# A change to a kernel

A Trainium2 kernel in Tile for eight cores. Each change is traced through the code before it is run; then its result is given, and at the end why.

## The inputs

From the reference program:

~~~python
kernel_name = 'mk_adj_resnorm_d2_adj_512_ea45e1'
~~~

The reference program's inputs, by name, type and shape, before any split over the cores:

~~~text
x: bfloat16 [3327, 512]
adj: bfloat16 [3327, 3327]
L0_gnn_W: bfloat16 [4, 512, 128]
L0_gnn_b: bfloat16 [4, 128]
L0_gnn_a_self: bfloat16 [4, 128]
L0_gnn_a_neigh: bfloat16 [4, 128]
L1_gnn_W_sa: bfloat16 [512, 512]
L1_gnn_a_sa: bfloat16 [1, 1024]
L1_gnn_W_gcnb: bfloat16 [512, 512]
L1_gnn_b_gcnb: bfloat16 [512]
L1_gnn_Wa: bfloat16 [1, 1024]
L1_gnn_ba: bfloat16 [1]
L1_gnn_Wb: bfloat16 [1, 1024]
L1_gnn_bb: bfloat16 [1]
~~~

## The kernel

This version passes the check below.

~~~python
from concourse import mybir
import concourse.bass as bass
from concourse.expressions import smin
from concourse.masks import make_identity
BF = mybir.dt.bfloat16
F32 = mybir.dt.float32
ALU = mybir.AluOpType
AF = mybir.ActivationFunctionType
ET = mybir.EngineType
GROUPS = [list(range(8))]
D = 512
H = 4
NR = 416
NJ = [128, 128, 128, 32]
OFF = [0, 128, 288, 256]
POOL_SLOTS = {0, 2, 4, 6, 9, 12, 14, 17, 19, 22}
def ti(s):
    return 3 * (s % 8) + s // 8 if s < 24 else s
def input_shard_spec():
    return {}
def kernel(tc, ins, outs):
    nc = tc.nc
    with tc.manual_schedule(engines={ET.PE, ET.Activation, ET.DVE, ET.Pool, ET.SP}):
        body(tc, nc, ins, outs[0])
def body(tc, nc, ins, out):
    x, adj = ins["x"], ins["adj"]
    pid = nc.partition_id()
    q0 = pid * 128
    ra = pid * 16 + 3072
    rb = smin(pid * 16 + 3200, 3311)
    ctx = []
    def open_pool(**k):
        p = tc.tile_pool(**k)
        ctx.append(p)
        return p.__enter__()
    cst = open_pool(name="cst", bufs=1)
    pp = open_pool(name="psum", bufs=8, space=bass.MemoryType.PSUM)
    work = open_pool(name="work", bufs=2)
    ppool = open_pool(name="ppool", bufs=10)
    def bank(dt=F32):
        return pp.tile([128, 512 if dt == F32 else 1024], dt, name="bank", tag="bank")
    W0 = cst.tile([128, H, 4, 128], BF, name="W0")
    nc.scalar.dma_start(out=W0[:], in_=ins["L0_gnn_W"][:, :, :].rearrange("h (p c) o -> p h c o", c=4))
    sm = cst.tile([8, 128], BF, name="sm")
    brow = cst.tile([1, 2, D], BF, name="brow")
    Xo = cst.tile([128, 4, D], BF, name="Xo")
    nc.vector.memset(Xo[:, 3, :], 0.0)
    xm = x[0:3072, :].rearrange("(j q) f -> q j f", j=3)
    am = adj[0:3072, :].rearrange("(j q) f -> q j f", j=3)
    nc.sync.dma_start(out=sm[0:4, :], in_=ins["L0_gnn_a_self"][:, :])
    nc.scalar.dma_start(out=sm[4:8, :], in_=ins["L0_gnn_a_neigh"][:, :])
    nc.sync.dma_start(out=Xo[:, 0:3, :], in_=xm[bass.ds(q0, 128), :, :])
    nc.sync.dma_start(out=Xo[0:16, 3, :], in_=x[bass.ds(ra, 16), :])
    nc.sync.dma_start(out=Xo[16:32, 3, :], in_=x[bass.ds(rb, 16), :])
    Ac = [cst.tile([128, 3, 1024 if cc < 3 else 256], BF, name=f"Ac{cc}", tag=f"big{cc}") for cc in range(4)]
    A3 = cst.tile([128, 3328], BF, name="A3")
    nc.vector.memset(A3[:], 0.0)
    def load_a(eng, cc):
        lo, w = 1024 * cc, (1024 if cc < 3 else 255)
        eng.dma_start(out=Ac[cc][:, :, 0:w], in_=am[bass.ds(q0, 128), :, lo:lo + w])
    load_a(nc.sync, 0)
    nc.sync.dma_start(out=A3[0:16, 0:3327], in_=adj[bass.ds(ra, 16), :])
    nc.sync.dma_start(out=A3[16:32, 0:3327], in_=adj[bass.ds(rb, 16), :])
    nc.scalar.dma_start(out=brow[:, 0, :], in_=ins["L0_gnn_b"][:, :].rearrange("(a h) o -> a (h o)", a=1))
    ident = cst.tile([128, 128], BF, name="ident")
    make_identity(nc, ident[:])
    ones = cst.tile([128, 128], BF, name="ones")
    nc.vector.memset(ones[:], 1.0)
    warm = cst.tile([128, D], BF, name="warm")
    nc.vector.memset(warm[:], 0.0)
    bw = bank()
    def filler(k, n=512):
        for _ in range(k):
            nc.tensor.matmul(bw[:, 0:n], lhsT=warm[:, 0:128], rhs=warm[:, 0:n], start=True, stop=True)
    filler(12)
    mhalf = cst.tile([128, 1], F32, name="mhalf")
    nc.vector.memset(mhalf[:], -0.5)
    town = cst.tile([128, 4, H], F32, name="town")
    nc.vector.memset(town[:], 0.0)
    sown = cst.tile([128, 4, H], F32, name="sown")
    nc.vector.memset(sown[:], 0.0)
    A25 = cst.tile([128, 4, 128], BF, name="A25")
    nc.gpsimd.memset(A25[:], 0.0)
    def arow(s, j):
        if s == 25:
            return A25[:, j, :]
        if j == 3:
            return A3[:, 128 * s:128 * s + 128]
        return Ac[s // 8][:, j, 128 * (s % 8):128 * (s % 8) + 128]
    aT = cst.tile([128, 8], BF, name="aT")
    b = bank(BF)
    nc.tensor.transpose(b[:, 0:8], sm[:], ident[:8, :8])
    nc.vector.tensor_copy(aT[:], b[:, 0:8])
    def wT(src, dst, engs):
        for h2 in range(2):
            b = bank(BF)
            for hi in range(2):
                for c in range(4):
                    nc.tensor.transpose(b[:, 512 * hi + 128 * c:512 * hi + 128 * c + 128], src(c, 2 * h2 + hi), ident[:])
            dv = dst[:, 2 * h2:2 * h2 + 2, :].rearrange("p a b -> p (a b)")
            if engs[h2] == 0:
                nc.vector.tensor_copy(dv, b[:])
            else:
                nc.scalar.copy(dv, b[:])
    W0T = cst.tile([128, 4, D], BF, name="W0T", tag="WT")
    wT(lambda c, h: W0[:, h, c, :], W0T, (0, 1))
    XT = cst.tile([128, 4, NR], BF, name="XT", tag="XT")
    for c2 in range(2):
        b = bank(BF)
        bv = b[:].rearrange("p (c n) -> p c n", c=2)
        for ci in range(2):
            for j in range(4):
                nc.tensor.transpose(bv[:, ci, OFF[j]:OFF[j] + NJ[j]], Xo[:, j, (2 * c2 + ci):D:4], ident[:, :NJ[j]])
        if c2 == 0:
            nc.vector.tensor_copy(XT[:, 0:2, :], bv[:, :, 0:NR])
        else:
            nc.scalar.copy(XT[:, 2:4, :], bv[:, :, 0:NR])
    filler(2, 384)
    b = bank()
    Wa = cst.tile([128, 4, 8], BF, name="Wa")
    bv = b[:, 0:32].rearrange("p (c k) -> p c k", c=4)
    for h in range(H):
        for c in range(4):
            nc.tensor.matmul(bv[:, c, h:8:4], lhsT=W0T[:, h, 128 * c:128 * c + 128], rhs=aT[:, h:8:4], start=True, stop=True)
    nc.vector.tensor_copy(Wa[:], bv)
    tall = cst.tile([128, 26, H], F32, name="tall")
    FA = [cst.tile([128, 8 if j < 3 else 2, 516], BF, name=f"FA{j}", tag=f"fa{j}") for j in range(4)]
    AT = cst.tile([128, 26, NR], BF, name="AT")
    abank = {}
    def build_mm(s0):
        b = bank(BF)
        bv = b[:].rearrange("p (c n) -> p c n", c=2)
        for si in range(2):
            for j in range(4):
                nc.tensor.transpose(bv[:, si, OFF[j]:OFF[j] + NJ[j]], arow(s0 + si, j), ident[:, :NJ[j]])
        abank[s0] = bv
    def build_ev(s0, eng):
        if eng == 0:
            nc.vector.tensor_copy(AT[:, s0:s0 + 2, :], abank[s0][:, :, 0:NR])
        else:
            nc.scalar.copy(AT[:, s0:s0 + 2, :], abank[s0][:, :, 0:NR])
    filler(2, 384)
    with tc.collective(replica_groups=GROUPS, shared_outs=[tall[:]] + [f[:] for f in FA], sems=5) as cc:
        sem = cc.sems
        b = bank()
        for j in range(4):
            for c in range(4):
                nc.tensor.matmul(b[:NJ[j], 8 * j:8 * j + 8], lhsT=XT[:, c, OFF[j]:OFF[j] + NJ[j]], rhs=Wa[:, c, :],
                                 start=c == 0, stop=c == 3)
        nc.vector.tensor_copy(town[:, 0:3, :], b[:, 0:24].rearrange("p (j h) -> p j h", h=8)[:, :, 4:8])
        nc.vector.tensor_copy(town[0:32, 3, :], b[0:32, 28:32])
        nc.vector.memset(Ac[1][0:1, 0, 0:2], 0.0)
        inc = cc.remote_dma_broadcast_einops(
            tall[:, 0:24, :].rearrange("p (r j) h -> p r (j h)", j=3), town[:, 0:3, :].rearrange("p j h -> p (j h)"),
            remote_sem=sem[0], repeat="R p f -> S p R f")
        inc += cc.remote_dma_broadcast_einops(tall[:, 24, :], town[0:16, 3, :], remote_sem=sem[0], repeat="R p f -> S (R p) f")
        inc += cc.remote_dma_broadcast_einops(tall[:, 25, :], town[16:32, 3, :], remote_sem=sem[0], repeat="R p f -> S (R p) f")
        nc.vector.tensor_copy(sown[:, 0:3, :], b[:, 0:24].rearrange("p (j h) -> p j h", h=8)[:, :, 0:4])
        nc.vector.tensor_copy(sown[0:32, 3, :], b[0:32, 24:28])
        wown = cst.tile([128, 4, H], F32, name="wown")
        nc.scalar.activation(wown[:], town[:], AF.Exp)
        u = cst.tile([128, H, NR], BF, name="u", tag="u")
        sB = cst.tile([128, NR], F32, name="sB", tag="sB")
        def own_s(h):
            b = bank()
            for c in range(4):
                nc.tensor.matmul(b[:, 0:NR], lhsT=Wa[:, c, h:h + 1].to_broadcast([128, 128]), rhs=XT[:, c, :], start=c == 0, stop=c == 3)
            if h < 3:
                nc.scalar.activation(u[:, h, :], b[:, 0:NR], AF.Exp, scale=0.8)
            else:
                nc.vector.tensor_copy(sB[:], b[:, 0:NR])
        finc = {}
        fbank = {}
        def feats_mm(j):
            n = NJ[j]
            b = bank()
            for c in range(4):
                nc.tensor.matmul(b[:n, :], lhsT=XT[:, c, OFF[j]:OFF[j] + n], rhs=W0[:, :, c, :], start=c == 0, stop=False)
            nc.tensor.matmul(b[:n, :], lhsT=ones[0:1, 0:n], rhs=brow[:, 0, :], start=False, stop=True)
            fbank[j] = b
        def feats(j):
            n = NJ[j]
            b = fbank[j]
            f = cst.tile([128, H, 129], BF, name=f"fo{j}", tag=f"fo{j}")
            nc.vector.tensor_tensor(f[:n, :, 0:128], b[:n, :].rearrange("p (h o) -> p h o", h=H),
                                    wown[:n, j, :].unsqueeze(2).to_broadcast([n, H, 128]), ALU.mult)
            nc.vector.tensor_copy(f[:n, :, 128:129], wown[:n, j, :].unsqueeze(2))
            fs = f[:].rearrange("p h o -> p (h o)")
            if j < 3:
                finc[j] = cc.remote_dma_broadcast_einops(FA[j][:], fs, remote_sem=sem[1 + j], repeat="R p f -> S p R f")
            else:
                i0 = cc.remote_dma_broadcast_einops(FA[3][:, 0, :], fs[0:16], remote_sem=sem[4], repeat="R p f -> S (R p) f")
                i0 += cc.remote_dma_broadcast_einops(FA[3][:, 1, :], fs[16:32], remote_sem=sem[4], repeat="R p f -> S (R p) f")
                finc[3] = i0
        own_s(0)
        build_mm(0)
        build_ev(0, 0)
        own_s(1)
        own_s(2)
        own_s(3)
        load_a(nc.sync, 1)
        load_a(nc.sync, 2)
        load_a(nc.sync, 3)
        build_mm(2)
        build_ev(2, 0)
        feats_mm(0)
        build_mm(4)
        feats_mm(1)
        build_mm(6)
        feats_mm(2)
        feats_mm(3)
        cc.wait_inc(sem[0], inc, acquire=[tall[:]])
        nt8 = cst.tile([128, 26, H], F32, name="nt8")
        nc.vector.tensor_scalar(nt8[:], tall[:], -0.8, None, ALU.mult)
        v = cst.tile([128, 26, H], F32, name="v")
        nc.scalar.activation(v[:], nt8[:], AF.Exp)
        feats(0)
        build_ev(4, 1)
        build_ev(6, 1)
        nc.gpsimd.tensor_copy(A25[:, 0:3, 0:112], Ac[3][:, :, 128:240])
        nc.gpsimd.tensor_copy(A25[:, 0:3, 113:128], Ac[3][:, :, 240:255])
        nc.gpsimd.tensor_copy(A25[0:32, 3, 0:112], A3[0:32, 3200:3312])
        nc.gpsimd.tensor_copy(A25[0:32, 3, 113:128], A3[0:32, 3312:3327])
        acc = [bank() for _ in range(4)]
        accR = bank()
        def aslice(jn, h):
            q = 4 * jn + h
            return acc[q // 3], 129 * (q % 3)
        pend = []
        done = [0, 0]
        def flush():
            for (P, f) in pend:
                for h in range(H):
                    nc.tensor.matmul(accR[32 * h:32 * h + 32, 0:129], lhsT=P[:, h, OFF[3]:OFF[3] + 32], rhs=f[:, 129 * h:129 * h + 129],
                                     start=done[1] == 0, stop=done[1] == 25, tile_position=(0, 32 * h), skip_group_check=True)
                done[1] += 1
            pend.clear()
        def mm(s, P):
            f = FA[s // 8][:, s % 8, :]
            for jn in range(3):
                for h in range(H):
                    a, o = aslice(jn, h)
                    nc.tensor.matmul(a[:, o:o + 129], lhsT=P[:, h, OFF[jn]:OFF[jn] + 128], rhs=f[:, 129 * h:129 * h + 129],
                                     start=(done[0] == 0 and o == 0), stop=done[0] == 25, skip_group_check=True)
            done[0] += 1
            pend.append((P, f))
            if done[0] % 5 == 0 or done[0] == 26:
                flush()
        Ps, Pts, rrs = {}, {}, {}
        due = []
        WsT = cst.tile([128, 4, D], BF, name="WsT", tag="WT")
        aT1 = cst.tile([128, 24], BF, name="aT1")
        V = cst.tile([128, 4, 2], BF, name="V")
        def act_r(i):
            rrs[i] = work.tile([128, NR], F32, name="rr", bufs=3)
            nc.scalar.activation(rrs[i][:], sB[:], AF.Relu, bias=tall[:, ti(i), 3:4])
        def mask(i):
            P = ppool.tile([128, H, NR], BF, name="P", tag="P")
            eng = nc.gpsimd if i in POOL_SLOTS else nc.vector
            eng.tensor_tensor(P[:], Pts.pop(i)[:], AT[:, i, :].unsqueeze(1).to_broadcast([128, H, NR]), ALU.mult)
            Ps[i] = P
            due.append((i + (4 if i in POOL_SLOTS else 1), i))
            due.sort()
        def step(i):
            if i % 2 == 0 and i + 8 < 26:
                build_mm(i + 8)
            Pts[i] = work.tile([128, H, NR], BF, name="Pt", tag="Pt", bufs=4)
            if i + 1 < 26:
                act_r(i + 1)
            nc.scalar.activation(Pts[i][:, 3, :], rrs.pop(i)[:], AF.Exp, scale=0.8, bias=nt8[:, ti(i), 3:4])
            if i % 2 == 1 and i + 7 < 26:
                build_ev(i + 7, 1)
            for h in range(3):
                nc.vector.tensor_scalar(Pts[i][:, h, :], u[:, h, :], v[:, ti(i), h:h + 1], None, ALU.max)
            if i > 0:
                mask(i - 1)
            if i in (1, 2, 3):
                feats(i)
            for _ in range(2):
                if i >= 5 and due and due[0][0] <= i - 1:
                    s_ = due.pop(0)[1]
                    mm(s_, Ps.pop(s_))
            if i == 14:
                b = bank(BF)
                nc.tensor.transpose(b[:, 0:24], sm1[:], ident[:24, :24])
                nc.scalar.copy(aT1[:], b[:, 0:24])
                wT(lambda c, o: Wsa[:, c, 128 * o:128 * o + 128], WsT, (1, 1))
            if i == 19:
                b = bank()
                bv = b[:, 0:8].rearrange("p (c k) -> p c k", c=4)
                for c in range(4):
                    for oc in range(4):
                        nc.tensor.matmul(bv[:, c, :], lhsT=WsT[:, oc, 128 * c:128 * c + 128], rhs=aT1[:, oc:8:4], start=oc == 0, stop=oc == 3)
                nc.scalar.copy(V[:], bv)
        act_r(0)
        for i in range(4):
            step(i)
        for j in range(4):
            cc.wait_inc(sem[1 + j], finc[j], acquire=[FA[j][:]])
    Wsa = cst.tile([128, 4, D], BF, name="Wsa")
    nc.vector.memset(Wsa[0:1, 0, 0:2], 0.0)
    nc.sync.dma_start(out=Wsa[:], in_=ins["L1_gnn_W_sa"][:, :].rearrange("(c p) f -> p c f", p=128))
    Wg = cst.tile([128, 4, D], BF, name="Wg")
    nc.sync.dma_start(out=Wg[:], in_=ins["L1_gnn_W_gcnb"][:, :].rearrange("(c p) f -> p c f", p=128))
    sm1 = cst.tile([24, 128], BF, name="sm1")
    nc.sync.dma_start(out=sm1[0:8, :], in_=ins["L1_gnn_a_sa"][:, :].rearrange("a (c p) -> (a c) p", p=128))
    nc.sync.dma_start(out=sm1[8:16, :], in_=ins["L1_gnn_Wa"][:, :].rearrange("a (c p) -> (a c) p", p=128))
    nc.sync.dma_start(out=sm1[16:24, :], in_=ins["L1_gnn_Wb"][:, :].rearrange("a (c p) -> (a c) p", p=128))
    nc.sync.dma_start(out=brow[:, 1, :], in_=ins["L1_gnn_b_gcnb"][:].rearrange("(a f) -> a f", a=1))
    bab = cst.tile([1, 2], BF, name="bab")
    nc.sync.dma_start(out=bab[:, 0:1], in_=ins["L1_gnn_ba"][:].rearrange("(a f) -> a f", a=1))
    nc.sync.dma_start(out=bab[:, 1:2], in_=ins["L1_gnn_bb"][:].rearrange("(a f) -> a f", a=1))
    for i in range(4, 26):
        step(i)
    mask(25)
    for _, s in due:
        mm(s, Ps.pop(s))
    def ln_a(y, n, eps):
        st = work.tile([128, 6], F32, name="st")
        nc.vector.bn_stats(st[:n, :], y)
        return st, y, n, eps
    def ln_b(q):
        st, y, n, eps = q
        mv = work.tile([128, 2], F32, name="mv", bufs=3)
        nc.vector.bn_aggr(mv[:n, :], st[:n, :])
        ve = work.tile([128, 1], F32, name="ve")
        nc.vector.tensor_scalar(ve[:n, :], mv[:n, 1:2], eps, None, ALU.add)
        rstd = work.tile([128, 1], F32, name="rstd", bufs=3)
        nc.gpsimd.tensor_tensor(rstd[:n, :], ve[:n, :], mhalf[:n, :], ALU.pow)
        return y, n, mv, rstd
    def ln_c(q, dst):
        y, n, mv, rstd = q
        nc.vector.tensor_scalar(dst, y, mv[:n, 0:1], rstd[:n, :], ALU.subtract, ALU.mult)
    def layernorm(y, n, dst, eps):
        ln_c(ln_b(ln_a(y, n, eps)), dst)
    at = cst.tile([128, 4, D], BF, name="at")
    def norm(j):
        rz = work.tile([128, H], F32, name="rz", bufs=4)
        if j < 3:
            for h in range(H):
                a, o = aslice(j, h)
                nc.vector.reciprocal(rz[:, h:h + 1], a[:, o + 128:o + 129])
            for h in range(H):
                a, o = aslice(j, h)
                nc.scalar.activation(at[:, j, 128 * h:128 * h + 128], a[:, o:o + 128], AF.Relu, scale=rz[:, h:h + 1])
        else:
            nc.vector.reciprocal(rz[:, 0:1], accR[:, 128:129])
            for h in range(H):
                nc.scalar.activation(at[0:32, 3, 128 * h:128 * h + 128], accR[32 * h:32 * h + 32, 0:128], AF.Relu,
                                     scale=rz[32 * h:32 * h + 32, 0:1])
    x1 = cst.tile([128, 4, D], BF, name="x1")
    nc.gpsimd.memset(x1[:, 3, :], 0.0)
    x1T = cst.tile([128, 4, NR], BF, name="x1T", tag="XT")
    XA = [cst.tile([128, 8 if j < 3 else 2, D], BF, name=f"XA{j}", tag=f"big{j}") for j in range(4)]
    sro = cst.tile([128, 4], F32, name="sro")
    nc.gpsimd.memset(sro[:], 0.0)
    sra = cst.tile([128, 26], F32, name="sra")
    with tc.collective(replica_groups=GROUPS, shared_outs=[sra[:]] + [t[:] for t in XA], sems=5) as cc:
        sem = cc.sems
        xinc = {}
        def send_x(j):
            if j < 3:
                xinc[j] = cc.remote_dma_broadcast_einops(XA[j][:], x1[:, j, :], remote_sem=sem[1 + j], repeat="R p f -> S p R f")
            else:
                i0 = cc.remote_dma_broadcast_einops(XA[3][:, 0, :], x1[0:16, 3, :], remote_sem=sem[4], repeat="R p f -> S (R p) f")
                i0 += cc.remote_dma_broadcast_einops(XA[3][:, 1, :], x1[16:32, 3, :], remote_sem=sem[4], repeat="R p f -> S (R p) f")
                xinc[3] = i0
        bsr = bank()
        ys = {}
        def y_bn(j):
            n = NJ[j]
            y = work.tile([128, D], BF, name="y", bufs=3)
            nc.vector.tensor_tensor(y[:n, :], at[:n, j, :], Xo[:n, j, :], ALU.add)
            ys[j] = ln_a(y[:n, :], n, 1e-5)
        def x_fin(j):
            n = NJ[j]
            ln_c(ys.pop(j), x1[:n, j, :])
            if j < 2:
                send_x(j)
        def x_t(j):
            n = NJ[j]
            b = bank(BF)
            bv = b[:, 0:512].rearrange("p (c n) -> p c n", c=4)
            for c in range(4):
                nc.tensor.transpose(bv[:, c, 0:n], x1[:, j, 128 * c:128 * c + 128], ident[:, :n])
            nc.scalar.copy(x1T[:, :, OFF[j]:OFF[j] + n], bv[:, :, 0:n])
            for c in range(4):
                nc.tensor.matmul(bsr[:n, j:j + 1], lhsT=x1T[:, c, OFF[j]:OFF[j] + n], rhs=V[:, c, 1:2], start=c == 0, stop=c == 3)
        norm(0)
        norm(1)
        y_bn(0)
        ys[0] = ln_b(ys[0])
        norm(2)
        y_bn(1)
        x_fin(0)
        ys[1] = ln_b(ys[1])
        norm(3)
        x_t(0)
        y_bn(2)
        x_fin(1)
        ys[2] = ln_b(ys[2])
        x_t(1)
        y_bn(3)
        x_fin(2)
        ys[3] = ln_b(ys[3])
        x_t(2)
        x_fin(3)
        x_t(3)
        nc.vector.tensor_copy(sro[:, 0:3], bsr[:, 0:3])
        nc.vector.tensor_copy(sro[0:32, 3:4], bsr[0:32, 3:4])
        inc = cc.remote_dma_broadcast_einops(sra[:, 0:24].rearrange("p (r j) -> p r j", j=3), sro[:, 0:3], remote_sem=sem[0], repeat="R p f -> S p R f")
        inc += cc.remote_dma_broadcast_einops(sra[:, 24:25], sro[0:16, 3:4], remote_sem=sem[0], repeat="R p f -> S (R p) f")
        inc += cc.remote_dma_broadcast_einops(sra[:, 25:26], sro[16:32, 3:4], remote_sem=sem[0], repeat="R p f -> S (R p) f")
        send_x(2)
        send_x(3)
        cc.wait_inc(sem[0], inc, acquire=[sra[:]])
        for j in range(4):
            cc.wait_inc(sem[1 + j], xinc[j], acquire=[XA[j][:]])
    slB = cst.tile([128, NR], F32, name="slB", tag="sB")
    b = bank()
    for c in range(4):
        nc.tensor.matmul(b[:, 0:NR], lhsT=V[:, c, 0:1].to_broadcast([128, 128]), rhs=x1T[:, c, :], start=c == 0, stop=c == 3)
    nc.scalar.copy(slB[:], b[:, 0:NR])
    x1d = cst.tile([128, 4, D], BF, name="x1d")
    nc.vector.tensor_scalar(x1d[:, 0:3, :], x1[:, 0:3, :], 2.0, None, ALU.mult)
    nc.vector.tensor_scalar(x1d[0:32, 3, :], x1[0:32, 3, :], 2.0, None, ALU.mult)
    esum = cst.tile([128, NR], F32, name="esum")
    nc.gpsimd.memset(esum[:], 0.0)
    nsr = cst.tile([128, 2, 26], F32, name="nsr")
    nc.vector.tensor_scalar(nsr[:, 0, :], sra[:], -1.0, None, ALU.mult)
    nc.vector.tensor_scalar(nsr[:, 1, :], sra[:], -0.01, None, ALU.mult)
    CH = ((0, 288, (0, 1, 3)), (288, NR, (2,)))
    es = []
    def egroup(g):
        s0, ns = 4 * g, min(4, 26 - 4 * g)
        Eq = ppool.tile([128, H, NR], BF, name="Eq", tag="P")
        E1 = work.tile([128, H, NR], BF, name="E1", tag="Pt", bufs=4)
        E2 = work.tile([128, H, NR], BF, name="E2", tag="Pt", bufs=4)
        for k in range(ns):
            s = s0 + k
            nc.scalar.activation(E1[:, k, :], slB[:], AF.Exp, scale=-1.0, bias=nsr[:, 0, ti(s):ti(s) + 1])
            nc.scalar.activation(E2[:, k, :], slB[:], AF.Exp, scale=-0.01, bias=nsr[:, 1, ti(s):ti(s) + 1])
        nc.vector.tensor_tensor(E1[:, 0:ns, :], E1[:, 0:ns, :], E2[:, 0:ns, :], ALU.min)
        nc.vector.tensor_tensor(Eq[:, 0:ns, :], E1[:, 0:ns, :], AT[:, s0:s0 + ns, :], ALU.mult)
        for k in range(ns):
            nc.gpsimd.tensor_tensor(esum[:], esum[:], Eq[:, k, :], ALU.add)
            es.append(Eq[:, k, :])
    def xcol(s, c):
        return XA[s // 8][:, s % 8, 128 * c:128 * c + 128]
    tsT = cst.tile([128, 4, NR], BF, name="tsT", tag="u")
    uT = cst.tile([128, 4, NR], BF, name="uT")
    ab = cst.tile([128, 4, 2], F32, name="ab")
    gb = cst.tile([128, 4, D], BF, name="gb")
    rden = cst.tile([128, 4], F32, name="rden")
    ox = [None] * 4
    def gates(j):
        n = NJ[j]
        ns = slice(OFF[j], OFF[j] + n)
        b = bank()
        for c in range(4):
            nc.tensor.matmul(b[:n, 0:2], lhsT=tsT[:, c, ns], rhs=aT1[:, 8 + c:24:8], start=c == 0, stop=False)
        for c in range(4):
            nc.tensor.matmul(b[:n, 0:2], lhsT=x1T[:, c, ns], rhs=aT1[:, 12 + c:24:8], start=False, stop=False)
        nc.tensor.matmul(b[:n, 0:2], lhsT=ones[0:1, 0:n], rhs=bab[:], start=False, stop=True)
        nc.scalar.activation(ab[:n, j, :], b[:n, 0:2], AF.Tanh, scale=0.5)
        nc.vector.tensor_scalar(ab[:n, j, :], ab[:n, j, :], 0.5, 0.5, ALU.mult, ALU.add)
        g = bank()
        for c in range(4):
            nc.tensor.matmul(g[:n, :], lhsT=tsT[:, c, ns], rhs=Wg[:, c, :], start=c == 0, stop=False)
        nc.tensor.matmul(g[:n, :], lhsT=ones[0:1, 0:n], rhs=brow[:, 1, :], start=False, stop=True)
        nc.scalar.activation(gb[:n, j, :], g[:n, :], AF.Copy, scale=ab[:n, j, 1:2])
    def den(j):
        n = NJ[j]
        b = bank()
        nc.tensor.matmul(b[:n, 0:1], lhsT=esb[:, OFF[j]:OFF[j] + n], rhs=ones[:, 0:1], start=True, stop=True)
        nc.vector.tensor_scalar(rden[:n, j:j + 1], b[:n, 0:1], 1e-5, None, ALU.add)
        nc.vector.reciprocal(rden[:n, j:j + 1], rden[:n, j:j + 1])
        nc.vector.tensor_tensor(rden[:n, j:j + 1], rden[:n, j:j + 1], ab[:n, j, 0:1], ALU.mult)
    def out_rows(j):
        n = NJ[j]
        hh = bank()
        for c in range(4):
            nc.tensor.matmul(hh[:n, :], lhsT=uT[:, c, OFF[j]:OFF[j] + n], rhs=Wsa[:, c, :], start=c == 0, stop=c == 3)
        z = work.tile([128, D], F32, name="z")
        nc.vector.scalar_tensor_tensor(z[:n, :], hh[:n, :], rden[:n, j:j + 1], gb[:n, j, :], ALU.mult, ALU.add)
        sg = work.tile([128, D], BF, name="sg")
        nc.scalar.activation(sg[:n, :], z[:n, :], AF.Tanh, scale=0.5)
        y = work.tile([128, D], BF, name="y", bufs=3)
        nc.vector.tensor_tensor(y[:n, :], sg[:n, :], x1d[:n, j, :], ALU.add)
        o = cst.tile([128, D], BF, name=f"ox{j}", tag=f"fo{j}")
        layernorm(y[:n, :], n, o[:n, :], 4e-5)
        ox[j] = o
    def agg(lo, hi, rhs, slots, accs):
        for s in slots:
            for c in range(4):
                nc.tensor.matmul(accs[c][:, 0:hi - lo], lhsT=xcol(s, c), rhs=rhs(s)[:, lo:hi], start=s == 0, stop=s == 25)
    def evac(dst, lo, hi, accs, engs):
        for c in range(4):
            if engs[c] == 0:
                nc.vector.tensor_copy(dst[:, c, lo:hi], accs[c][:, 0:hi - lo])
            else:
                nc.scalar.copy(dst[:, c, lo:hi], accs[c][:, 0:hi - lo])
    at_rhs = lambda s: AT[:, s, :]
    e_rhs = lambda s: es[s]
    accT = [bank() for _ in range(4)]
    agg(0, 288, at_rhs, range(26), accT)
    for g in range(4):
        egroup(g)
    evac(tsT, 0, 288, accT, (0, 0, 0, 0))
    for g in range(4, 7):
        egroup(g)
    esb = cst.tile([128, NR], BF, name="esb")
    nc.gpsimd.tensor_copy(esb[:], esum[:])
    accE = [bank() for _ in range(4)]
    agg(0, 288, e_rhs, range(26), accE)
    evac(uT, 0, 288, accE, (0, 1, 0, 1))
    for j in (0, 1, 3):
        gates(j)
    for j in range(4):
        if j != 2:
            den(j)
    OA = [cst.tile([128, 8 if j < 3 else 2, D], BF, name=f"OA{j}", tag=f"fa{j}") for j in range(4)]
    om = out[0:3072, :].rearrange("(j r p) f -> j p r f", r=8, j=3, p=128)
    with tc.collective(replica_groups=GROUPS, shared_outs=[t[:] for t in OA], sems=4) as cc:
        sem = cc.sems
        def send_o(j):
            o = ox[j]
            if j < 3:
                i0 = cc.remote_dma_broadcast_einops(OA[j][:], o[:], remote_sem=sem[j], repeat="R p f -> S p R f")
            else:
                i0 = cc.remote_dma_broadcast_einops(OA[3][:, 0, :], o[0:16], remote_sem=sem[3], repeat="R p f -> S (R p) f")
                i0 += cc.remote_dma_broadcast_einops(OA[3][:, 1, :], o[16:32], remote_sem=sem[3], repeat="R p f -> S (R p) f")
            return i0
        oinc = {}
        for j in (0, 1, 3):
            out_rows(j)
            oinc[j] = send_o(j)
        for j in (0, 1, 3):
            cc.wait_inc(sem[j], oinc[j], acquire=[OA[j][:]])
        nc.sync.dma_start(out=om[0], in_=OA[0][:])
        nc.sync.dma_start(out=om[1], in_=OA[1][:])
        nc.sync.dma_start(out=out[3072:3200, :], in_=OA[3][:, 0, :])
        nc.sync.dma_start(out=out[3200:3312, :], in_=OA[3][0:112, 1, :])
        nc.sync.dma_start(out=out[3312:3327, :], in_=OA[3][113:128, 1, :])
        accT = [bank() for _ in range(4)]
        agg(288, NR, at_rhs, range(26), accT)
        evac(tsT, 288, NR, accT, (0, 1, 0, 1))
        accE = [bank() for _ in range(4)]
        agg(288, NR, e_rhs, range(12), accE)
        gates(2)
        den(2)
        agg(288, NR, e_rhs, range(12, 26), accE)
        evac(uT, 288, NR, accE, (0, 1, 0, 1))
        out_rows(2)
        oinc[2] = send_o(2)
        cc.wait_inc(sem[2], oinc[2], acquire=[OA[2][:]])
    nc.sync.dma_start(out=om[2], in_=OA[2][:])
    for p in reversed(ctx):
        p.__exit__(None, None, None)
~~~

## The check

Each version is built for the chip and then run in the instruction-level simulator with its race detector on. The run must end, and the outputs must be finite and agree with the reference within bounds. A version can fail by a data race, a semaphore race, a deadlock, NaN or inf, wrong values, a read of memory that it has not written, or a refusal by the build. The simulator fills memory that was never written with NaN and refuses most reads of bytes that still belong to an earlier tile. Tile gives a tile its slot at its first write; tiles of one tag take their slots in the order in which the code first writes them, while other ready work may be reordered; a deadlock over slots is found when the kernel is built.

## Change 1, to the kernel above

~~~diff
--- before.py
+++ after.py
@@ -39,12 +39,16 @@
     ppool = open_pool(name="ppool", bufs=10)
     def bank(dt=F32):
         return pp.tile([128, 512 if dt == F32 else 1024], dt, name="bank", tag="bank")
+    warm = cst.tile([128, D], BF, name="warm")
+    nc.vector.memset(warm[:], 0.0)
+    A3 = cst.tile([128, 3328], BF, name="A3")
+    nc.vector.memset(A3[:], 0.0)
     W0 = cst.tile([128, H, 4, 128], BF, name="W0")
     nc.scalar.dma_start(out=W0[:], in_=ins["L0_gnn_W"][:, :, :].rearrange("h (p c) o -> p h c o", c=4))
     sm = cst.tile([8, 128], BF, name="sm")
     brow = cst.tile([1, 2, D], BF, name="brow")
     Xo = cst.tile([128, 4, D], BF, name="Xo")
-    nc.vector.memset(Xo[:, 3, :], 0.0)
+    nc.gpsimd.memset(Xo[:, 3, :], 0.0)
     xm = x[0:3072, :].rearrange("(j q) f -> q j f", j=3)
     am = adj[0:3072, :].rearrange("(j q) f -> q j f", j=3)
     nc.sync.dma_start(out=sm[0:4, :], in_=ins["L0_gnn_a_self"][:, :])
@@ -53,8 +57,6 @@
     nc.sync.dma_start(out=Xo[0:16, 3, :], in_=x[bass.ds(ra, 16), :])
     nc.sync.dma_start(out=Xo[16:32, 3, :], in_=x[bass.ds(rb, 16), :])
     Ac = [cst.tile([128, 3, 1024 if cc < 3 else 256], BF, name=f"Ac{cc}", tag=f"big{cc}") for cc in range(4)]
-    A3 = cst.tile([128, 3328], BF, name="A3")
-    nc.vector.memset(A3[:], 0.0)
     def load_a(eng, cc):
         lo, w = 1024 * cc, (1024 if cc < 3 else 255)
         eng.dma_start(out=Ac[cc][:, :, 0:w], in_=am[bass.ds(q0, 128), :, lo:lo + w])
@@ -66,8 +68,6 @@
     make_identity(nc, ident[:])
     ones = cst.tile([128, 128], BF, name="ones")
     nc.vector.memset(ones[:], 1.0)
-    warm = cst.tile([128, D], BF, name="warm")
-    nc.vector.memset(warm[:], 0.0)
     bw = bank()
     def filler(k, n=512):
         for _ in range(k):
@@ -192,17 +192,14 @@
                 i0 = cc.remote_dma_broadcast_einops(FA[3][:, 0, :], fs[0:16], remote_sem=sem[4], repeat="R p f -> S (R p) f")
                 i0 += cc.remote_dma_broadcast_einops(FA[3][:, 1, :], fs[16:32], remote_sem=sem[4], repeat="R p f -> S (R p) f")
                 finc[3] = i0
+        own_s(3)
         own_s(0)
         build_mm(0)
         build_ev(0, 0)
         own_s(1)
         own_s(2)
-        own_s(3)
         load_a(nc.sync, 1)
-        load_a(nc.sync, 2)
-        load_a(nc.sync, 3)
         build_mm(2)
-        build_ev(2, 0)
         feats_mm(0)
         build_mm(4)
         feats_mm(1)
@@ -214,13 +211,6 @@
         nc.vector.tensor_scalar(nt8[:], tall[:], -0.8, None, ALU.mult)
         v = cst.tile([128, 26, H], F32, name="v")
         nc.scalar.activation(v[:], nt8[:], AF.Exp)
-        feats(0)
-        build_ev(4, 1)
-        build_ev(6, 1)
-        nc.gpsimd.tensor_copy(A25[:, 0:3, 0:112], Ac[3][:, :, 128:240])
-        nc.gpsimd.tensor_copy(A25[:, 0:3, 113:128], Ac[3][:, :, 240:255])
-        nc.gpsimd.tensor_copy(A25[0:32, 3, 0:112], A3[0:32, 3200:3312])
-        nc.gpsimd.tensor_copy(A25[0:32, 3, 113:128], A3[0:32, 3312:3327])
         acc = [bank() for _ in range(4)]
         accR = bank()
         def aslice(jn, h):
@@ -244,7 +234,7 @@
                                      start=(done[0] == 0 and o == 0), stop=done[0] == 25, skip_group_check=True)
             done[0] += 1
             pend.append((P, f))
-            if done[0] % 5 == 0 or done[0] == 26:
+            if done[0] in (5, 10, 15, 20, 24, 26):
                 flush()
         Ps, Pts, rrs = {}, {}, {}
         due = []
@@ -280,21 +270,22 @@
                 if i >= 5 and due and due[0][0] <= i - 1:
                     s_ = due.pop(0)[1]
                     mm(s_, Ps.pop(s_))
-            if i == 14:
+            if i == 24:
                 b = bank(BF)
                 nc.tensor.transpose(b[:, 0:24], sm1[:], ident[:24, :24])
                 nc.scalar.copy(aT1[:], b[:, 0:24])
-                wT(lambda c, o: Wsa[:, c, 128 * o:128 * o + 128], WsT, (1, 1))
-            if i == 19:
-                b = bank()
-                bv = b[:, 0:8].rearrange("p (c k) -> p c k", c=4)
-                for c in range(4):
-                    for oc in range(4):
-                        nc.tensor.matmul(bv[:, c, :], lhsT=WsT[:, oc, 128 * c:128 * c + 128], rhs=aT1[:, oc:8:4], start=oc == 0, stop=oc == 3)
-                nc.scalar.copy(V[:], bv)
         act_r(0)
-        for i in range(4):
-            step(i)
+        step(0)
+        feats(0)
+        nc.vector.memset(Ac[2][0:1, 0, 0:2], 0.0)
+        load_a(nc.sync, 2)
+        load_a(nc.sync, 3)
+        build_ev(2, 1)
+        step(1)
+        build_ev(4, 1)
+        step(2)
+        build_ev(6, 1)
+        step(3)
         for j in range(4):
             cc.wait_inc(sem[1 + j], finc[j], acquire=[FA[j][:]])
     Wsa = cst.tile([128, 4, D], BF, name="Wsa")
@@ -312,9 +303,21 @@
     nc.sync.dma_start(out=bab[:, 1:2], in_=ins["L1_gnn_bb"][:].rearrange("(a f) -> a f", a=1))
     for i in range(4, 26):
         step(i)
+        if i == 11:
+            nc.gpsimd.tensor_copy(A25[:, 0:3, 0:112], Ac[3][:, :, 128:240])
+            nc.gpsimd.tensor_copy(A25[:, 0:3, 113:128], Ac[3][:, :, 240:255])
+            nc.gpsimd.tensor_copy(A25[0:32, 3, 0:112], A3[0:32, 3200:3312])
+            nc.gpsimd.tensor_copy(A25[0:32, 3, 113:128], A3[0:32, 3312:3327])
     mask(25)
+    wT(lambda c, o: Wsa[:, c, 128 * o:128 * o + 128], WsT, (1, 1))
     for _, s in due:
         mm(s, Ps.pop(s))
+    b = bank()
+    bv = b[:, 0:8].rearrange("p (c k) -> p c k", c=4)
+    for c in range(4):
+        for oc in range(4):
+            nc.tensor.matmul(bv[:, c, :], lhsT=WsT[:, oc, 128 * c:128 * c + 128], rhs=aT1[:, oc:8:4], start=oc == 0, stop=oc == 3)
+    vbank = bv
     def ln_a(y, n, eps):
         st = work.tile([128, 6], F32, name="st")
         nc.vector.bn_stats(st[:n, :], y)
@@ -337,9 +340,12 @@
     def norm(j):
         rz = work.tile([128, H], F32, name="rz", bufs=4)
         if j < 3:
-            for h in range(H):
+            h = 0
+            while h < H:
                 a, o = aslice(j, h)
-                nc.vector.reciprocal(rz[:, h:h + 1], a[:, o + 128:o + 129])
+                k = min(H - h, 3 - o // 129)
+                nc.vector.reciprocal(rz[:, h:h + k], a[:, o + 128:o + 129 * k:129])
+                h += k
             for h in range(H):
                 a, o = aslice(j, h)
                 nc.scalar.activation(at[:, j, 128 * h:128 * h + 128], a[:, o:o + 128], AF.Relu, scale=rz[:, h:h + 1])
@@ -370,7 +376,7 @@
         def y_bn(j):
             n = NJ[j]
             y = work.tile([128, D], BF, name="y", bufs=3)
-            nc.vector.tensor_tensor(y[:n, :], at[:n, j, :], Xo[:n, j, :], ALU.add)
+            (nc.vector if j == 0 else nc.gpsimd).tensor_tensor(y[:n, :], at[:n, j, :], Xo[:n, j, :], ALU.add)
             ys[j] = ln_a(y[:n, :], n, 1e-5)
         def x_fin(j):
             n = NJ[j]
@@ -388,6 +394,7 @@
                 nc.tensor.matmul(bsr[:n, j:j + 1], lhsT=x1T[:, c, OFF[j]:OFF[j] + n], rhs=V[:, c, 1:2], start=c == 0, stop=c == 3)
         norm(0)
         norm(1)
+        nc.scalar.copy(V[:], vbank)
         y_bn(0)
         ys[0] = ln_b(ys[0])
         norm(2)
~~~

### Trace

1. The hunks in order.
 - Top: `warm` and `A3` are allocated and memset earlier; the memset of `Xo[:, 3, :]` moves from vector to gpsimd.
 - First collective: `own_s(3)` goes first. `load_a` 2 and 3, `build_ev(2/4/6)` and `feats(0)` move in among steps 0 to 3. A new memset touches `Ac[2][0:1, 0, 0:2]`. Tags include bank and big2/big3.
 - `flush` points become 5, 10, 15, 20, 24, 26 (`accR`, tag P).
 - The `aT1` transpose moves from step 14 to 24. `wT` into `WsT` moves after `mask(25)`, and the V matmuls after the last `mm`.
 - The four `A25` copies move after step 11.
 - `norm` takes grouped reciprocals with stride 129.
 - `y_bn` runs on gpsimd for j = 1, 2, 3.
 - `nc.scalar.copy(V[:], vbank)` stands after `norm(1)`.

2. Top hunk. Could a DMA into `Xo[0:16, 3, :]` land before the gpsimd zeros? Both write one tile, and the memset stands first, so the tracked write-after-write dependency makes the DMA wait. The operand is SBUF bf16, which gpsimd may write. `A3` is likewise memset before its two DMAs, and `warm` before `filler(12)`. No allocation changes size.

3. Banks in the first collective (8 slots of one 2 KiB bank). By `build_mm(2)`, the town, `own_s` and `build_mm(0)` banks all have readers earlier in program order. PE then first-writes ab2, fb0, ab4, fb1, ab6, fb2, fb3, and none of these is evacuated before `step(0)` any more. That is 7. `step(0)` calls `build_mm(8)`: 8. Is there a ninth before a release? `bw` has its last use in `filler(2, 384)` before the collective. `acc` and `accR` are only named here; their first write is in `mm`, at i >= 5. So eight fit exactly.

4. Does the eighth slot wait on something behind it? It needs the town bank (DVE copies), the `own_s` banks (ACT exps and the DVE `sB` copy) and ab0 (`build_ev(0, 0)`, DVE) released. All of these precede `cc.wait_inc(sem[0], ...)` and the nt8/v instructions on their engines, and none needs ab8. There is no cycle.
 The next first write is `build_mm(10)` in step 2. Before it come `feats(0)` (fb0), `build_ev(2, 1)`, step 1's `build_ev(8, 1)` and `feats(1)` (fb1), and `build_ev(4, 1)`. Five banks have been given up by earlier instructions.

5. Who writes `AT` before each mask? Step 1 does `mask(0)` and step 2 `mask(1)`: `build_ev(0, 0)`. Step 3 does `mask(2)`: `build_ev(2, 1)` before step 1. Step 5 does `mask(4)`: `build_ev(4, 1)` after step 1. Step 7 does `mask(6)`: `build_ev(6, 1)` after step 2. Step 9 does `mask(8)`: step 1's `build_ev`. Every slot is written first.

6. Adjacency loads. `build_mm(8)` in step 0 reads `Ac[1]`; `load_a(nc.sync, 1)` is still ahead. `Ac[2]` is first read by `build_mm(16)` in step 8, after its load. The new memset touches two elements of partition 0, which the load then overwrites (0:1024); the dependency orders them. Could SP be stuck? The load waits for a DVE memset that follows `feats(0)`, and nothing on DVE up to there needs `Ac[2]`. `Ac[3]` column 255 is unwritten; reads end at 0:128 for slot 24 and 255 for `A25`.

7. `feats(0)` after `step(0)`: `fbank[0]` and `wown` exist, and `finc[0]` is set before the `wait_inc` loop after `step(3)`. Each `finc[j]` still has its own semaphore, and each is waited on once. `own_s(3)` first only moves the `sB` write earlier, ahead of `act_r(0)`.

8. `A25`. The memset is at the start, the copies follow step 11, and the only reader is `build_mm(24)` in step 16 through `arow(25, j)`. The sources `Ac[3]` and `A3` are loaded by then. On gpsimd the copies sit between `mask(9)` (step 10) and `mask(12)` (step 13), both independent of them. `XA3` reuses big3, but only in the second collective, after these reads in program order.

9. Flush. At done 5, 10, 15, 20 five P tiles are flushed each time; at 24 four, at 26 two: 5+5+5+5+4+2 = 26, so `done[1] == 25` still falls on the last one. `start` remains on `done[1] == 0`. The old rule flushed at 25, so `pend` is now never longer than before, and the 10 P slots are freed no later.

10. Banks at the tail. The five accumulators are live. Step 24 adds one for `aT1`, read by ACT at once. `sm1` was loaded before step 4. After `mask(25)`, `wT` adds two, evacuated by ACT (engs 1, 1): at most 8 even with the `aT1` bank still held. The V bank takes a slot that one of those ACT copies frees, and they do not depend on PE work behind it. `WsT` shares tag WT with `W0T`, whose last read is the `Wa` matmuls, long past. `Wsa` is memset in two elements, then DMA-loaded before step 4, so `wT` reads loaded data.

11. V. The matmuls read `WsT` and `aT1[:, oc:8:4]`, both written above. Each column group c runs start to stop before the next opens, so the bank-wide bit clear that the Trainium skill gives in "PSUM — Partial Sum Buffer" never hits an open sum. `vbank = bv` is [128, 4, 2], matching `V`. Is V read before the moved copy? The first reader is `x_t(0)`, after `norm(3)`; the copy stands after `norm(1)`. The vbank plus five accumulators is 6. `bsr` and the `x_t` bank are first written in `x_t(0)`, when every norm has been emitted.

12. Grouped reciprocals. j = 0: q 0, o 0, k 3 gives `128:387:129` = 128, 257, 386; then q 3, k 1 gives `128:129:129`. j = 1: q 4, o 129, k 2 gives 257, 386; then q 6, k min(2, 3) = 2 gives 128, 257. j = 2: q 8, o 258, k 1 gives 386; then q 9, k 3. Counts 3+1, 2+2, 1+3 fill `rz` columns 0 to 3 in h order. All indices lie below 512. It is one PSUM tensor input for VectorE, which is legal. DVE in `norm(1)` and ACT in `norm(0)` share `acc[1]`, so a collision is a fair question; Tile serializes two engines on one bank of a tensor.

13. `y_bn` on gpsimd. `at`, `Xo` and `y` are SBUF bf16, so the "GPSIMD cannot access PSUM" rule in the Trainium skill's "Trainium Kernel Development and Optimization" is not touched. The order on gpsimd is pow 0, y1, `send_x(0)`, pow 1, y2, `send_x(1)`, pow 2, y3, pow 3. DVE's `bn_stats` of y1 waits for gpsimd's y1, which waits for ACT's `norm(1)` and stands behind pow 0, whose inputs DVE writes earlier in its order. `y` has bufs=3; y3 needs y0's slot, released by `x_fin(0)` on DVE well before. No cycle. For j = 3 both reads are rows 0:32, written by `norm(3)` and the DMAs.

14. Weighing. No fault was met. The tightest place is the eighth bank taken by `build_mm(8)`, closed by every earlier non-surviving bank having its reader ahead of it; next is the late `V` copy, closed by its place before `x_t(0)`. What `tc.collective` emits on entry is not printed, but its semaphores and buffers keep their pairing. The forecast is a pass.

Verdict before the run: it passes the check (chance of passing: 87 in 100).

### Result

The version passed the check.

## Why change 1 passed

A near version read memory that it had not written, or went out of bounds:

~~~text
concourse.bass_interp.WorkerFailure: Worker process crashed during simulation: 1 (exit code 1), 2 (exit code 1), 4 (exit code 1)
Worker 1 raised RuntimeError: Attempt to read data for sbuf tensor Ac3_133 (id: 15) accessed memory that's uninitialized
(The other workers' errors are in this exception's `raised`, and on stderr.)
~~~

From that version to this one:

~~~diff
--- before.py
+++ after.py
@@ -212,8 +212,4 @@
         v = cst.tile([128, 26, H], F32, name="v")
         nc.scalar.activation(v[:], nt8[:], AF.Exp)
-        nc.gpsimd.tensor_copy(A25[:, 0:3, 0:112], Ac[3][:, :, 128:240])
-        nc.gpsimd.tensor_copy(A25[:, 0:3, 113:128], Ac[3][:, :, 240:255])
-        nc.gpsimd.tensor_copy(A25[0:32, 3, 0:112], A3[0:32, 3200:3312])
-        nc.gpsimd.tensor_copy(A25[0:32, 3, 113:128], A3[0:32, 3312:3327])
         acc = [bank() for _ in range(4)]
         accR = bank()
@@ -308,4 +304,9 @@
     for i in range(4, 26):
         step(i)
+        if i == 11:
+            nc.gpsimd.tensor_copy(A25[:, 0:3, 0:112], Ac[3][:, :, 128:240])
+            nc.gpsimd.tensor_copy(A25[:, 0:3, 113:128], Ac[3][:, :, 240:255])
+            nc.gpsimd.tensor_copy(A25[0:32, 3, 0:112], A3[0:32, 3200:3312])
+            nc.gpsimd.tensor_copy(A25[0:32, 3, 113:128], A3[0:32, 3312:3327])
     mask(25)
     wT(lambda c, o: Wsa[:, c, 128 * o:128 * o + 128], WsT, (1, 1))
~~~

The easiest place to break is the read of `Ac[3]` by the `A25` copies. The change moves `load_a(nc.sync, 3)` from the block after the `own_s` calls to a place after `step(0)` and `feats(0)`. It is the only writer of those bytes before the copies.

In the near version the four copies still followed `nc.scalar.activation(v[:], nt8[:], AF.Exp)`, ahead of that load in the code. Tile orders a read after the writes traced before it, and here none was. Its run stopped with "Attempt to read data for sbuf tensor Ac3_133", "accessed memory that's uninitialized". The message names the tensor, not the instruction; the reader is likely `nc.gpsimd.tensor_copy(A25[:, 0:3, 0:112], Ac[3][:, :, 128:240])`, the first of the two copies that read it.

The passing version puts the copies under `if i == 11:`, after the load, so they depend on the DMA. They also stand before `build_mm(24)` in step 16, the only reader of `A25` through `arow(25, j)`. The copied columns end at 255, which is what the load fills.

In the kernel before the change the same copies were safe because `load_a(nc.sync, 3)` stood ahead of them. The deciding rule, that the write must precede the read in traced order, comes from the code and the message.

On a chip. No chip run of this version is shown, and a pass in the simulator leaves that open.

The trace in hindsight. The forecast was right. Step 8 decided it: it places the copies after step 11, says the sources "are loaded by then", and finds the reader in step 16. Step 6 supplies the column bound. The final weighing ranked the eighth bank and the late `V` copy as the riskiest places instead; the run settles that both build and end.

Step 9 is false in "the 10 P slots are freed no later": the 25th tile was flushed at 25 under `done[0] % 5 == 0` and now waits until 26. No `mask` follows it, so nothing in the loop needs that slot. Its sum of 26 holds. The recounted numbers of steps 3, 4, 10 and 12 hold. No step rested on a guess; the final step says that what `tc.collective` emits is not printed.

To carry over. When a load is moved later in a Tile kernel, list every read of its buffer, including small side copies on another engine, and check that each still stands after the load and before its own consumer.
